# Four-layer image network: capsule routing, spline convolution, attention, final convolution

A Trainium2 kernel in Tile, and a series of changes to it. Each change is traced through the code, then its result is given.

The kernel runs four layers in sequence, with normalisation statistics between them, and keeps the intermediate images `x1`, `x2` and `x3` in DRAM. `layer0` handles 128 tiles of two image rows: GpSimd normalises the input, TensorE convolves and sums into PSUM, and ScalarE and VectorE carry out squash and routing. Its tile bodies are generators; a new one starts every `APART` turns, so the code of neighbouring tiles is interleaved. `layer1` forms spline bases and a SiLU branch for strips of 16 rows, `layer2` computes attention per image and channel, and `layer3` applies a 3x3 convolution with a residual. Every SBUF and PSUM buffer comes from a pool with a fixed number of slots per tag, and the framework derives the waits between conflicting accesses from the recorded reads and writes.

## The kernel

This version passes the check below.

~~~python
from contextlib import ExitStack
import numpy as np
import concourse.bass as bass
import concourse.tile as tile
from concourse import mybir
from concourse._compat import with_exitstack
F32 = mybir.dt.float32
AF = mybir.ActivationFunctionType
ALU = mybir.AluOpType
AX = mybir.AxisListType
PSUM = bass.MemoryType.PSUM
DRAM = bass.MemoryType.DRAM
B, C, H, W = 8, 16, 256, 256
P = 128
WP = W + 2
GRID_H = 0.4
EPS = 1e-5
APART = 5
_CONST = {}
def _consts():
    p = np.arange(P)
    hi, lo = p // 16, p % 16
    q = np.arange(64)
    sel = np.stack([a * 8 + hi[:, None] == q[None, :] for a in range(8)], 1)
    parts = {
        "ident": np.eye(P),
        "pair": 0.5 * (p[:, None] // 2 == p[None, :] // 2),
        "group": (lo[:, None] // 2 == lo[None, :] // 2) / 16.0,
        "same_lo": lo[:, None] == lo[None, :],
        "ones": np.ones((P, P)),
        "mean": np.full((P, P), 1.0 / P),
        "hi8": hi[:, None] == np.arange(8)[None, :],
        "row0": p[:, None] == np.arange(16)[None, :],
        "sel": sel.reshape(P, 8 * 64),
        "centre": -(hi[:, None] - 3.5),
    }
    at = 0
    cols = []
    for name, a in parts.items():
        a = np.asarray(a, np.float32)
        _CONST[name] = (at, a.shape[1])
        at += a.shape[1]
        cols.append(a)
    return np.ascontiguousarray(np.concatenate(cols, 1))
def _embedding():
    n = 256
    pos = np.arange(C * n, dtype=np.float32)[:, None]
    step = np.float32(-(np.log(10000.0) / n))
    div = np.exp(np.arange(0, n, 2, dtype=np.float32) * step).astype(np.float32)
    ang = (pos * div).astype(np.float32)
    emb = np.zeros((C * n, n), np.float32)
    emb[:, 0::2] = np.sin(ang)
    emb[:, 1::2] = np.cos(ang)
    emb = emb.reshape(C, 2, P, 2, 8, 16)
    return np.ascontiguousarray(emb.transpose(2, 1, 0, 4, 3, 5)).reshape(P, 2, C, n)
def _layout(w0, bw, sw, sc, bias, wq, bq, wk, bk, wv, bv, w3):
    w0 = w0.reshape(3, 3, C, P)
    l0 = np.zeros((4, 2, C, 2, 2, P), np.float32)
    for j in range(2):
        for kh in range(3):
            l0[j + kh, 0, :, j, 0] = w0[kh, 0]
            l0[j + kh, 1, :, j, 0] = w0[kh, 1]
            l0[j + kh, 0, :, j, 1] = w0[kh, 2]
    l0 = l0.reshape(P, 4 * P)
    sw = sw.transpose(4, 1, 2, 3, 0).reshape(P, 81 * C)
    sc = np.broadcast_to(sc.transpose(1, 2, 3, 0).reshape(1, C, 81 * C), (8, C, 81 * C)).reshape(P, 81 * C)
    bt = bw.transpose(1, 2, 3, 0).reshape(C, 9, 3, 3, C)
    main = np.zeros((8, C, 9, 3, 8, C), np.float32)
    halo = np.zeros((2, C, 9, 3, 8, C), np.float32)
    for ro in range(8):
        for dh in range(3):
            ri = ro + dh - 1
            if 0 <= ri < 8:
                main[ri, :, :, :, ro] = bt[:, :, dh]
            else:
                halo[int(ri == 8), :, :, :, ro] = bt[:, :, dh]
    main = main.reshape(P, 9 * 3 * P)
    halo = halo.reshape(32, 9 * 3 * P)
    b1 = np.tile(bias, 8).reshape(P, 1)
    qk = np.concatenate([wq.T, wk.T], 1).reshape(2, P, 512).transpose(1, 0, 2)
    v = wv.T.reshape(2, P, 256).transpose(1, 0, 2)
    bqk = np.broadcast_to(np.concatenate([bq, bk]), (P, 512))
    b2v = bv.reshape(2, P).T
    l3 = np.zeros((B, C, 9, B, C), np.float32)
    for dh in range(3):
        for dw in range(3):
            for b in range(B):
                l3[b, :, dh * 3 + dw, b] = w3[:, :, 2 - dh, 2 - dw].T
    l3 = l3.reshape(P, 9 * P)
    made = dict(l0=l0, sw=sw, sc=sc, main=main, halo=halo, b1=b1, qk=qk, v=v, bqk=bqk, b2v=b2v, l3=l3)
    return {k: np.ascontiguousarray(a, np.float32) for k, a in made.items()}
class _Net:
    def __init__(self, ctx, tc, d, out):
        self.tc, self.nc, self.d, self.out = tc, tc.nc, d, out
        self.const = ctx.enter_context(tc.tile_pool(name="const", bufs=1))
        self.dram = ctx.enter_context(tc.tile_pool(name="scratch", bufs=1, space=DRAM))
        nc = self.nc
        nc.scalar.preload_act_table_set("natural_log_exp_and_others")
        n = d["consts"].shape[1]
        ct = self.const.tile([P, n], F32, name="ct")
        nc.sync.dma_start(out=ct, in_=d["consts"])
        self.k = {name: ct[:, at : at + w] for name, (at, w) in _CONST.items()}
        self.x1 = self.dram.tile([B, 8, C, 32, W], F32, name="x1")
        self.x2 = [self.dram.tile([16, 8, C, 16, 2, 16], F32, name=f"x2_{b}") for b in range(B)]
        self.x3 = self.dram.tile([P, 2, 16, 8, W], F32, name="x3")
    def rstd(self, pool, var, name):
        nc = self.nc
        n = var.shape[1]
        v = pool.tile([P, n], F32, name=f"{name}_v")
        nc.vector.tensor_scalar(v, var, EPS, None, ALU.add)
        r = pool.tile([P, n], F32, name=f"{name}_r")
        nc.scalar.activation(r, v, AF.Ln)
        nc.scalar.activation(r, r, AF.Exp, scale=-0.5)
        t = pool.tile([P, n], F32, name=f"{name}_t")
        nc.vector.tensor_tensor(t, r, r, ALU.mult)
        nc.vector.tensor_tensor(t, t, v, ALU.mult)
        nc.vector.tensor_scalar(t, t, -0.5, 1.5, ALU.mult, ALU.add)
        nc.vector.tensor_tensor(r, r, t, ALU.mult)
        return r
    def combine(self, pool, psum, avg, mean, var, name):
        nc = self.nc
        n = mean.shape[1]
        ps = psum.tile([P, n], F32, name=f"{name}_pm", tag="gn")
        nc.tensor.matmul(ps, avg, mean, start=True, stop=True)
        m = pool.tile([P, n], F32, name=f"{name}_m")
        nc.vector.tensor_copy(m, ps)
        e = pool.tile([P, n], F32, name=f"{name}_e")
        nc.vector.tensor_tensor(e, mean, m, ALU.subtract)
        nc.vector.tensor_tensor(e, e, e, ALU.mult)
        nc.vector.tensor_tensor(e, e, var, ALU.add)
        ps2 = psum.tile([P, n], F32, name=f"{name}_pv", tag="gn")
        nc.tensor.matmul(ps2, avg, e, start=True, stop=True)
        return m, self.rstd(pool, ps2, name)
    def by_channel(self, pool, psum, m, r, name):
        nc = self.nc
        dg = pool.tile([P, 2, 8], F32, name=f"{name}_dg")
        nc.vector.tensor_scalar(dg[:, 0, :], self.k["hi8"], m, None, ALU.mult)
        nc.vector.tensor_scalar(dg[:, 1, :], self.k["hi8"], r, None, ALU.mult)
        ps = psum.tile([P, 2, 8], F32, name=f"{name}_pb", tag="gn")
        nc.tensor.matmul(ps, self.k["same_lo"], dg, start=True, stop=True)
        out = self.const.tile([P, 2, 8], F32, name=f"{name}_bc")
        nc.vector.tensor_copy(out, ps)
        return out
    def stats_bc(self, st, name):
        nc, tc = self.nc, self.tc
        with tc.tile_pool(name=f"{name}_sb", bufs=1) as pool, tc.tile_pool(
            name=f"{name}_ps", bufs=1, space=PSUM
        ) as psum:
            mv = pool.tile([P, 2], F32, name=f"{name}_mv")
            nc.vector.bn_aggr(mv, st.rearrange("p n s -> p (n s)"))
            m, r = self.combine(pool, psum, self.k["pair"], mv[:, 0:1], mv[:, 1:2], name)
            return self.by_channel(pool, psum, m, r, name)
    def stats0(self):
        nc, tc = self.nc, self.tc
        x = self.d["x"].rearrange("b c h w -> (b c) (h w)")
        n, cols = 16, 4096
        with tc.tile_pool(name="s0", bufs=3) as pool, tc.tile_pool(name="s0s", bufs=1) as one:
            st = one.tile([P, n * 8, 6], F32, name="st0")
            for i in range(n):
                t = pool.tile([P, cols], F32, name="xs")
                nc.sync.dma_start(out=t, in_=x[:, i * cols : (i + 1) * cols])
                for j in range(8):
                    nc.vector.bn_stats(st[:, i * 8 + j, :], t[:, j * 512 : (j + 1) * 512])
            return self.stats_bc(st, "g0")
    def squash(self, pool, psum, s, name):
        nc = self.nc
        sq = pool.tile([P, 512], F32, name="sq", tag="q_sq")
        nc.scalar.activation(sq, s, AF.Square)
        n2 = psum.tile([P, 512], F32, name="n2", tag="n2", bufs=2)
        nc.tensor.matmul(n2, self.k["same_lo"], sq, start=True, stop=True)
        nc.vector.tensor_scalar(sq, n2, 1e-18, None, ALU.max)
        f = pool.tile([P, 512], F32, name="f", tag="q_f")
        nc.scalar.activation(f, sq, AF.Ln)
        nc.scalar.activation(sq, sq, AF.Ln, bias=1.0)
        nc.vector.scalar_tensor_tensor(f, f, 0.5, sq, ALU.mult, ALU.subtract)
        nc.scalar.activation(f, f, AF.Exp)
        p = pool.tile([P, 512], F32, name=name, tag=f"q_{name}")
        nc.vector.tensor_tensor(p, s, f, ALU.mult)
        return p
    def route(self, pools, v, p, name):
        nc = self.nc
        big, small, psum = pools
        bc = p.unsqueeze(1).to_broadcast([P, 8, 512])
        pr = big.tile([P, 8, 512], F32, name="pr", tag="big")
        nc.vector.tensor_tensor(pr, v, bc, ALU.mult)
        pl = psum.tile([64, 512], F32, name="pl", tag="cv", bufs=3)
        sel = self.k["sel"].rearrange("p (a m) -> p a m", a=8)
        for a in range(8):
            nc.tensor.matmul(pl, sel[:, a, :], pr[:, a, :], start=a == 0, stop=a == 7)
        ls = small.tile([64, 512], F32, name="ls")
        nc.scalar.copy(ls, pl)
        yield
        lg = psum.tile([P, 4, 8, 8], F32, name="lg", tag="lg", bufs=2)
        for k in range(4):
            nc.tensor.transpose(
                lg[:, k].rearrange("p a b -> p (a b)"), ls[:, k * P : (k + 1) * P], self.k["ident"][:64, :64]
            )
        mx = small.tile([P, 4, 8], F32, name="mx")
        nc.vector.tensor_reduce(mx, lg.rearrange("p k a b -> p k b a"), AX.X, ALU.max)
        e = small.tile([P, 4, 8, 8], F32, name="e")
        nc.vector.tensor_tensor(e, lg, mx.unsqueeze(2).to_broadcast([P, 4, 8, 8]), ALU.subtract)
        nc.scalar.activation(e, e, AF.Exp)
        sm = small.tile([P, 4, 8], F32, name="sm")
        nc.vector.tensor_reduce(sm, e.rearrange("p k a b -> p k b a"), AX.X, ALU.add)
        nc.vector.reciprocal(sm, sm)
        nc.vector.tensor_tensor(e, e, sm.unsqueeze(2).to_broadcast([P, 4, 8, 8]), ALU.mult)
        rt = psum.tile([64, 512], F32, name="rt", tag="rt", bufs=1)
        for k in range(4):
            nc.tensor.transpose(
                rt[:, k * P : (k + 1) * P], e[:, k].rearrange("p a b -> p (a b)"), self.k["ident"]
            )
        rs = small.tile([64, 512], F32, name="rs")
        nc.scalar.copy(rs, rt)
        rd = self.dram.tile([8, 8, 512], F32, name="rd", bufs=3)
        nc.sync.dma_start(out=rd.rearrange("a b x -> (a b) x"), in_=rs)
        wv = big.tile([P, 8, 512], F32, name="wv", tag="big")
        for b in range(B):
            nc.sync.dma_start(
                out=wv[b * 16 : b * 16 + 16], in_=rd[:, b, :].unsqueeze(0).to_broadcast([16, 8, 512])
            )
        yield
        nc.vector.tensor_tensor(wv, wv, v, ALU.mult)
        nc.vector.tensor_tensor(wv[:, 0:4], wv[:, 0:4], wv[:, 4:8], ALU.add)
        nc.vector.tensor_tensor(wv[:, 0:2], wv[:, 0:2], wv[:, 2:4], ALU.add)
        s = small.tile([P, 512], F32, name=name)
        nc.vector.tensor_tensor(s, wv[:, 0], wv[:, 1], ALU.add)
        yield
        return s
    def layer0(self, bc, tiles=range(128)):
        nc, tc = self.nc, self.tc
        x = self.d["x"]
        xf = x.rearrange("b c h w -> (b c) (h w)")
        with ExitStack() as st:
            one = st.enter_context(tc.tile_pool(name="l0_one", bufs=1))
            io = st.enter_context(tc.tile_pool(name="l0_io", bufs=2))
            big = st.enter_context(tc.tile_pool(name="l0_big", bufs=3))
            small = st.enter_context(tc.tile_pool(name="l0_small", bufs=2))
            psum = st.enter_context(tc.tile_pool(name="l0_ps", bufs=1, space=PSUM))
            w = one.tile([P, 2, 2, P], F32, name="w0")
            nc.sync.dma_start(out=w.rearrange("p j k m -> p (j k m)"), in_=self.d["l0"])
            stats = self.const.tile([P, 128, 6], F32, name="st1")
            mean = bc[:, 0, :].unsqueeze(2)
            rstd = bc[:, 1, :].unsqueeze(2)
            ring = []
            for i in range(3):
                t = one.tile([P, 8, WP], F32, name=f"raw{i}")
                nc.vector.tensor_copy(t, mean.to_broadcast([P, 8, WP]))
                ring.append(t)
            def load(i):
                h = 2 * i
                raw = ring[i % 3]
                for r in range(4):
                    row = h - 1 + r
                    if not 0 <= row < H:
                        at = slice(r * 32, r * 32 + 32)
                        nc.vector.tensor_copy(raw[at], mean[at].to_broadcast([32, 8, WP]))
                        continue
                    for dx in range(2):
                        at = r * 32 + dx * 16
                        nc.sync.dma_start(
                            out=raw[at : at + 16, :, 1 - dx : 1 - dx + W],
                            in_=x[:, :, row, :].rearrange("a c w -> c a w"),
                        )
                res = io.tile([P, 512], F32, name="res", bufs=4)
                nc.sync.dma_start(out=res, in_=xf[:, h * W : h * W + 512])
                xn = io.tile([P, 8, WP], F32, name="xn")
                nc.gpsimd.tensor_tensor(xn, raw, mean.to_broadcast([P, 8, WP]), ALU.subtract)
                nc.gpsimd.tensor_tensor(xn, xn, rstd.to_broadcast([P, 8, WP]), ALU.mult)
                x4 = io.tile([P, 4, WP], F32, name="x4")
                nc.gpsimd.tensor_tensor(x4, xn[:, 0:4], xn[:, 4:8], ALU.add)
                nc.gpsimd.tensor_tensor(x4[:, 0:2], x4[:, 0:2], x4[:, 2:4], ALU.add)
                nc.gpsimd.tensor_tensor(x4[:, 0], x4[:, 0], x4[:, 1], ALU.add)
                return xn, x4, res
            tiles = list(tiles)
            loaded = {tiles[0]: load(tiles[0])}
            def one_tile(i):
                h = 2 * i
                if i + 1 in tiles:
                    loaded[i + 1] = load(i + 1)
                xn, x4, res = loaded.pop(i)
                v = big.tile([P, 8, 512], F32, name="v", bufs=2)
                for j in range(2):
                    for a in range(0, 8, 2):
                        cv = psum.tile([P, 2, W], F32, name="cv", tag="cv", bufs=3)
                        for k in range(2):
                            nc.tensor.matmul(
                                cv,
                                w[:, j, k, :],
                                xn[:, a : a + 2, 2 * k : 2 * k + W],
                                start=k == 0,
                                stop=k == 1,
                            )
                        nc.scalar.copy(v[:, a : a + 2, j * W : (j + 1) * W], cv)
                    yield
                ms = psum.tile([P, 2, W], F32, name="ms", tag="n2", bufs=2)
                for j in range(2):
                    for k in range(2):
                        nc.tensor.matmul(
                            ms[:, j],
                            w[:, j, k, :],
                            x4[:, 0, 2 * k : 2 * k + W],
                            start=k == 0,
                            stop=k == 1,
                        )
                s1 = small.tile([P, 512], F32, name="s1")
                nc.scalar.activation(s1, ms.rearrange("p j w -> p (j w)"), AF.Copy, scale=0.125)
                pools = (big, small, psum)
                p1 = self.squash(small, psum, s1, "p1")
                yield
                s2 = yield from self.route(pools, v, p1, "s2")
                p2 = self.squash(small, psum, s2, "p2")
                nc.vector.tensor_tensor(p2, p2, p1, ALU.add)
                yield
                s3 = yield from self.route(pools, v, p2, "s3")
                p3 = self.squash(small, psum, s3, "p3")
                y = io.tile([P, 512], F32, name="y")
                nc.vector.tensor_tensor(y, p3, res, ALU.add)
                nc.vector.bn_stats(stats[:, i, :], y)
                for b in range(B):
                    nc.sync.dma_start(
                        out=self.x1[b, h % 8 : h % 8 + 2, :, h // 8, :].rearrange("r c w -> c r w"),
                        in_=y[b * 16 : b * 16 + 16].rearrange("c (r w) -> c r w", r=2),
                    )
            going = []
            todo = list(tiles)
            turn = 0
            while todo or going:
                if todo and turn % APART == 0:
                    going.append(one_tile(todo.pop(0)))
                turn += 1
                going = [g for g in going if next(g, "end") != "end"]
            return stats
    def layer1(self, bc, images=range(B), strips=range(16)):
        nc, tc = self.nc, self.tc
        with ExitStack() as st:
            one = st.enter_context(tc.tile_pool(name="l1_one", bufs=1))
            tw = one.tile([P, 10, 3, 8, C], F32, name="tw")
            wm = one.tile([P, 3, P], F32, name="wm")
            wh = one.tile([32, 3, P], F32, name="wh")
            with tc.tile_pool(name="l1_w", bufs=1) as pool:
                sw = pool.tile([P, 9, 9 * C], F32, name="sw")
                nc.sync.dma_start(out=sw.rearrange("p m f -> p (m f)"), in_=self.d["sw"])
                sc = pool.tile([P, 9, 9 * C], F32, name="sc")
                nc.sync.dma_start(out=sc.rearrange("p m f -> p (m f)"), in_=self.d["sc"])
                main = pool.tile([P, 9, 3 * P], F32, name="main")
                nc.sync.dma_start(out=main.rearrange("p m f -> p (m f)"), in_=self.d["main"])
                halo = pool.tile([32, 9, 3 * P], F32, name="halo")
                nc.sync.dma_start(out=halo.rearrange("p m f -> p (m f)"), in_=self.d["halo"])
                nc.vector.tensor_tensor(sw, sw, sc, ALU.mult)
                ws = pool.tile([P, 3, 3, C], F32, name="ws")
                wf = ws.rearrange("p h w o -> p (h w o)")
                nc.vector.tensor_reduce(wf, sw.rearrange("p m f -> p f m"), AX.X, ALU.add)
                nc.vector.tensor_scalar(wf, wf, 1.0 / 6.0, None, ALU.mult)
                nc.vector.memset(tw, 0.0)
                for dh in range(3):
                    for ro in range(8):
                        nc.vector.tensor_copy(tw[:, ro + dh, :, ro, :], ws[:, dh])
                nc.vector.tensor_reduce(
                    wm.rearrange("p w m -> p (w m)"), main.rearrange("p m f -> p f m"), AX.X, ALU.add
                )
                nc.vector.tensor_reduce(
                    wh.rearrange("p w m -> p (w m)"), halo.rearrange("p m f -> p f m"), AX.X, ALU.add
                )
            io = st.enter_context(tc.tile_pool(name="l1_io", bufs=2))
            mid = st.enter_context(tc.tile_pool(name="l1_mid", bufs=2))
            psum = st.enter_context(tc.tile_pool(name="l1_ps", bufs=3, space=PSUM))
            b1 = one.tile([P, 1], F32, name="b1")
            nc.sync.dma_start(out=b1, in_=self.d["b1"])
            sd = one.tile([P, 8], F32, name="sd")
            nc.vector.tensor_scalar(sd, bc[:, 1, :], 1.0 / GRID_H, None, ALU.mult)
            bd = one.tile([P, 8], F32, name="bd")
            nc.vector.tensor_tensor(bd, bc[:, 0, :], sd, ALU.mult)
            nc.vector.tensor_scalar(bd, bd, -1.0, self.k["centre"], ALU.mult, ALU.add)
            def bases(pool, out, d):
                shape = list(d.shape)
                e2 = pool.tile(shape, F32, name="e2")
                nc.vector.tensor_scalar(e2, d, 2.0, 2.0, ALU.min, ALU.subtract)
                e1 = pool.tile(shape, F32, name="e1")
                nc.vector.tensor_scalar(e1, d, 1.0, 1.0, ALU.min, ALU.subtract)
                q = pool.tile(shape, F32, name="q")
                nc.scalar.activation(q, e2, AF.Square)
                nc.scalar.activation(d, e1, AF.Square, scale=2.0)
                nc.vector.tensor_tensor(q, q, e2, ALU.mult)
                nc.gpsimd.tensor_tensor(d, d, e1, ALU.mult)
                nc.vector.tensor_tensor(out, d, q, ALU.subtract)
            d0 = one.tile([P, 1], F32, name="d0")
            nc.scalar.activation(d0, self.k["centre"], AF.Abs)
            z0 = one.tile([P, 1], F32, name="z0")
            bases(one, z0, d0)
            zrow = one.tile([P, WP], F32, name="zrow")
            nc.vector.tensor_copy(zrow, z0.to_broadcast([P, WP]))
            ring = []
            for i in range(3):
                t = one.tile([P, 8, 2, WP], F32, name=f"bases{i}")
                for col in (0, WP - 1):
                    nc.vector.tensor_copy(
                        t[:, :, :, col : col + 1].rearrange("p r k o -> p (r k) o"),
                        z0.unsqueeze(1).to_broadcast([P, 16, 1]),
                    )
                ring.append(t)
            sring = []
            for i in range(2):
                s = one.tile([P, 2, WP], F32, name=f"silu{i}")
                nc.vector.memset(s, 0.0)
                hs = one.tile([32, 2, WP], F32, name=f"halo{i}")
                nc.vector.memset(hs, 0.0)
                sring.append((s, hs))
            stats = self.const.tile([P, 8, 16, 6], F32, name="st2")
            def silu(out, raw, b, n):
                z = io.tile([n, 2, W], F32, name=f"z{n}")
                nc.vector.tensor_scalar(z, raw, bc[:n, 0, b : b + 1], bc[:n, 1, b : b + 1], ALU.subtract, ALU.mult)
                g = io.tile([n, 2, W], F32, name=f"g{n}")
                nc.scalar.activation(g, z, AF.Sigmoid)
                nc.vector.tensor_tensor(out, z, g, ALU.mult)
            def spline_strip(b, j):
                t = ring[j % 3]
                for half in range(2):
                    rs = slice(half * 4, half * 4 + 4)
                    raw = io.tile([P, 4, 2, W], F32, name="rep")
                    for s in range(8):
                        nc.sync.dma_start(
                            out=raw[s * 16 : s * 16 + 16],
                            in_=self.x1[b, rs, :, 2 * j : 2 * j + 2, :].rearrange("r c k w -> c r k w"),
                        )
                    d = mid.tile([P, 4, 2, W], F32, name="d")
                    nc.scalar.activation(d, raw, AF.Abs, bias=bd[:, b : b + 1], scale=sd[:, b : b + 1])
                    bases(mid, t[:, rs, :, 1 : 1 + W], d)
            def conv_strip(b, j):
                cur = ring[j % 3]
                up = ring[(j - 1) % 3][:, 7, 1, :] if j else zrow
                down = ring[(j + 1) % 3][:, 0, 0, :] if j < 15 else zrow
                res = io.tile([P, 2, W], F32, name="res1")
                nc.sync.dma_start(
                    out=res, in_=self.x1[b, :, :, 2 * j : 2 * j + 2, :].rearrange("r c k w -> (r c) k w")
                )
                hr = io.tile([32, 2, W], F32, name="hr")
                if j in (0, 15):
                    nc.vector.tensor_copy(hr, bc[:32, 0, b : b + 1].unsqueeze(1).to_broadcast([32, 2, W]))
                k0 = int(j == 0)
                nc.sync.dma_start(out=hr[0:16, k0:], in_=self.x1[b, 7, :, 2 * j - 1 + k0 : 2 * j + 1, :])
                k1 = 2 - int(j == 15)
                nc.sync.dma_start(out=hr[16:32, :k1], in_=self.x1[b, 0, :, 2 * j + 1 : 2 * j + 1 + k1, :])
                s, hs = sring[j % 2]
                silu(s[:, :, 1 : 1 + W], res, b, P)
                silu(hs[:, :, 1 : 1 + W], hr, b, 32)
                ps = psum.tile([P, 2, W], F32, name="ps")
                first = True
                for rr in range(8):
                    for dx in range(3):
                        nc.tensor.matmul(
                            ps,
                            tw[:, rr + 1, dx].rearrange("p r o -> p (r o)"),
                            cur[:, rr, :, dx : dx + W],
                            start=first,
                            stop=False,
                        )
                        first = False
                for k, rr, src in ((0, 0, up), (1, 0, cur[:, 7, 0, :]), (0, 9, cur[:, 0, 1, :]), (1, 9, down)):
                    for dx in range(3):
                        nc.tensor.matmul(
                            ps[:, k],
                            tw[:, rr, dx].rearrange("p r o -> p (r o)"),
                            src[:, dx : dx + W],
                            start=False,
                            stop=False,
                        )
                for dx in range(3):
                    nc.tensor.matmul(ps, wh[:, dx, :], hs[:, :, dx : dx + W], start=False, stop=False)
                for dx in range(3):
                    nc.tensor.matmul(ps, wm[:, dx, :], s[:, :, dx : dx + W], start=False, stop=dx == 2)
                y = io.tile([P, 16, 2, 16], F32, name="y1")
                for k in range(2):
                    nc.vector.scalar_tensor_tensor(
                        y[:, :, k, :],
                        ps[:, k].rearrange("p (n j) -> p n j", j=16),
                        b1,
                        res[:, k].rearrange("p (n j) -> p n j", j=16),
                        ALU.add,
                        ALU.add,
                    )
                nc.vector.bn_stats(stats[:, b, j, :], y.rearrange("p n k j -> p (n k j)"))
                nc.sync.dma_start(
                    out=self.x2[b][j].rearrange("r c n k j -> (r c) (n k j)"),
                    in_=y.rearrange("p n k j -> p (n k j)"),
                )
            for b in images:
                spline_strip(b, 0)
                for j in strips:
                    if j < 15:
                        spline_strip(b, j + 1)
                    conv_strip(b, j)
            return stats
    def stats2(self, st):
        nc, tc = self.nc, self.tc
        with tc.tile_pool(name="g2_sb", bufs=1) as pool, tc.tile_pool(name="g2_ps", bufs=1, space=PSUM) as psum:
            mv = pool.tile([P, 2, 8], F32, name="g2_mv")
            for b in range(B):
                nc.vector.bn_aggr(mv[:, :, b], st[:, b].rearrange("p n s -> p (n s)"))
            m, r = self.combine(pool, psum, self.k["group"], mv[:, 0], mv[:, 1], "g2")
            dg = pool.tile([P, 2, 8, 16], F32, name="g2_dg")
            for i, t in enumerate((m, r)):
                nc.vector.tensor_tensor(
                    dg[:, i],
                    self.k["row0"].unsqueeze(1).to_broadcast([P, 8, 16]),
                    t.unsqueeze(2).to_broadcast([P, 8, 16]),
                    ALU.mult,
                )
            ps = psum.tile([P, 256], F32, name="g2_pb", tag="gn")
            nc.tensor.matmul(ps, self.k["ones"], dg.rearrange("p i b c -> p (i b c)"), start=True, stop=True)
            out = self.const.tile([P, 2, 8, 16], F32, name="g2_bc")
            nc.vector.tensor_copy(out.rearrange("p i b c -> p (i b c)"), ps)
            return out
    def layer2(self, bc, images=range(B), channels=range(C)):
        nc, tc = self.nc, self.tc
        with ExitStack() as st:
            one = st.enter_context(tc.tile_pool(name="l2_one", bufs=1))
            load = st.enter_context(tc.tile_pool(name="l2_load", bufs=2))
            mid = st.enter_context(tc.tile_pool(name="l2_mid", bufs=2))
            psum = st.enter_context(tc.tile_pool(name="l2_ps", bufs=2, space=PSUM))
            wqk = one.tile([P, 2, 512], F32, name="wqk")
            nc.sync.dma_start(out=wqk, in_=self.d["qk"])
            wv = one.tile([P, 2, 256], F32, name="wv2")
            nc.sync.dma_start(out=wv, in_=self.d["v"])
            bqk = one.tile([P, 512], F32, name="bqk")
            nc.sync.dma_start(out=bqk, in_=self.d["bqk"])
            bv = one.tile([P, 2], F32, name="bv")
            nc.sync.dma_start(out=bv, in_=self.d["b2v"])
            emb = one.tile([P, 2, C, 256], F32, name="emb")
            nc.sync.dma_start(out=emb, in_=self.d["emb"])
            stats = self.const.tile([P, P, 6], F32, name="st3")
            for b in images:
                x2 = self.x2[b]
                pt = load.tile([P, 2, 8, C, 32], F32, name="pt")
                for hn in range(16):
                    at = hn % 8 * 16
                    nc.sync.dma_start(
                        out=pt[at : at + 16, hn // 8].rearrange("n r c f -> n (r c) f"),
                        in_=x2[hn].rearrange("r c n k j -> n (r c) (k j)"),
                    )
                for c in channels:
                    if c % 8 == 0:
                        res = load.tile([P, 8, 16, 2, 16], F32, name="res2")
                        nc.sync.dma_start(
                            out=res.rearrange("p c n k j -> p (c n k j)"),
                            in_=x2[:, :, c : c + 8].rearrange("h r c n k j -> (h r) (c n k j)"),
                        )
                    self.attend(mid, psum, b, c, pt, res, emb, wqk, wv, bqk, bv, bc, stats)
            return stats
    def attend(self, mid, psum, b, c, pt, res, emb, wqk, wv, bqk, bv, bc, stats):
        nc = self.nc
        t = mid.tile([P, 2, 8, 32], F32, name="t")
        nc.vector.tensor_scalar(
            t, pt[:, :, :, c, :], bc[:, 0, b, c : c + 1], bc[:, 1, b, c : c + 1], ALU.subtract, ALU.mult
        )
        t = t.rearrange("p h r f -> p h (r f)")
        nc.gpsimd.tensor_tensor(t, t, emb[:, :, c, :], ALU.add)
        qk = mid.tile([P, 2, 512], F32, name="qk")
        for k in range(2):
            ps = psum.tile([P, 512], F32, name="pqk")
            for n in range(2):
                nc.tensor.matmul(ps, t[:, n, k * P : (k + 1) * P], wqk[:, n, :], start=n == 0, stop=n == 1)
            nc.vector.tensor_tensor(qk[:, k, :], ps, bqk, ALU.add)
        pv = psum.tile([P, 2, 256], F32, name="pv")
        vt = mid.tile([P, 2, 2, 2, 8, 8], F32, name="vt")
        for k in range(2):
            for n in range(2):
                nc.tensor.matmul(pv[:, k], wv[:, n, k * P : (k + 1) * P], t[:, n, :], start=n == 0, stop=n == 1)
        for k in range(2):
            src = pv[:, k].rearrange("p (r i o s) -> p o i r s", r=8, i=2, o=2)
            for o in range(2):
                nc.scalar.activation(vt[:, k, o], src[:, o], AF.Identity, bias=bv[:, k : k + 1])
        ps = psum.tile([P, 2, 256], F32, name="psc")
        for k in range(2):
            for n in range(2):
                nc.tensor.matmul(
                    ps[:, k],
                    qk[:, n, 256 + k * P : 256 + (k + 1) * P],
                    qk[:, n, 0:256],
                    start=n == 0,
                    stop=n == 1,
                )
        a = mid.tile([P, 2, 256], F32, name="a")
        nc.scalar.activation(a, ps, AF.Sigmoid, scale=1.0 / 16.0)
        po = psum.tile([P, 2, 256], F32, name="po")
        for o in range(2):
            for k in range(2):
                nc.tensor.matmul(
                    po[:, o], vt[:, k, o].rearrange("p i r s -> p (i r s)"), a[:, k, :], start=k == 0, stop=k == 1
                )
        y = mid.tile([P, 2, 16, 16], F32, name="y2", bufs=3)
        nc.vector.tensor_tensor(
            y,
            po.rearrange("p o (n j) -> p o n j", j=16),
            res[:, c % 8].rearrange("p n k j -> p k n j"),
            ALU.add,
        )
        y = y.rearrange("p o n j -> p o (n j)")
        i = b * C + c
        nc.vector.bn_stats(stats[:, i, :], y.rearrange("p o w -> p (o w)"))
        nc.sync.dma_start(out=self.x3[i].rearrange("k h r w -> (h r) k w"), in_=y)
    def stats3(self, st):
        nc, tc = self.nc, self.tc
        with tc.tile_pool(name="g3_sb", bufs=1) as pool, tc.tile_pool(name="g3_ps", bufs=1, space=PSUM) as psum:
            mv = pool.tile([P, 2, P], F32, name="g3_mv")
            for i in range(P):
                nc.vector.bn_aggr(mv[:, :, i], st[:, i])
            pm = psum.tile([P, P], F32, name="g3_pm0", tag="gn")
            nc.tensor.matmul(pm, self.k["mean"], mv[:, 0], start=True, stop=True)
            e = pool.tile([P, P], F32, name="g3_e0")
            nc.vector.tensor_tensor(e, mv[:, 0], pm, ALU.subtract)
            nc.vector.tensor_tensor(e, e, e, ALU.mult)
            nc.vector.tensor_tensor(e, e, mv[:, 1], ALU.add)
            own = pool.tile([P, 2], F32, name="g3_own")
            for i, a in enumerate((mv[:, 0], e)):
                pc = psum.tile([P, 1], F32, name="g3_pc", tag="gn")
                nc.tensor.matmul(pc, a, self.k["mean"][:, 0:1], start=True, stop=True)
                nc.vector.tensor_copy(own[:, i : i + 1], pc)
            m, r = self.combine(pool, psum, self.k["pair"], own[:, 0:1], own[:, 1:2], "g3")
            out = self.const.tile([P, 2], F32, name="g3_out")
            nc.vector.tensor_copy(out[:, 0:1], m)
            nc.vector.tensor_copy(out[:, 1:2], r)
            return out
    def layer3(self, mr, strips=range(16)):
        nc, tc = self.nc, self.tc
        out = self.out.rearrange("b c h w -> (b c) h w")
        with ExitStack() as st:
            one = st.enter_context(tc.tile_pool(name="l3_one", bufs=1))
            io = st.enter_context(tc.tile_pool(name="l3_io", bufs=2))
            psum = st.enter_context(tc.tile_pool(name="l3_ps", bufs=4, space=PSUM))
            w = one.tile([P, 9, P], F32, name="w3")
            nc.sync.dma_start(out=w.rearrange("p t m -> p (t m)"), in_=self.d["l3"])
            for hn in strips:
                xs = io.tile([P, 18, W], F32, name="x3s")
                nc.sync.dma_start(out=xs[:, 0, :], in_=self.x3[:, 1, (hn - 1) % 16, 7, :])
                nc.sync.dma_start(
                    out=xs[:, 1:17, :].rearrange("p (k r) w -> p k (r w)", k=2),
                    in_=self.x3[:, :, hn].rearrange("p k r w -> p k (r w)"),
                )
                nc.sync.dma_start(out=xs[:, 17, :], in_=self.x3[:, 0, (hn + 1) % 16, 0, :])
                xn = io.tile([P, 18, WP], F32, name="x3n")
                nc.vector.tensor_scalar(xn[:, :, 1 : 1 + W], xs, mr[:, 0:1], mr[:, 1:2], ALU.subtract, ALU.mult)
                nc.vector.tensor_copy(xn[:, :, 0:1], xn[:, :, W : W + 1])
                nc.vector.tensor_copy(xn[:, :, WP - 1 : WP], xn[:, :, 1:2])
                y = io.tile([P, 16, W], F32, name="y3")
                for r in range(0, 16, 2):
                    ps = psum.tile([P, 2, W], F32, name="p3s")
                    for tap in range(9):
                        dh, dw = tap // 3, tap % 3
                        nc.tensor.matmul(
                            ps,
                            w[:, tap, :],
                            xn[:, r + dh : r + dh + 2, dw : dw + W],
                            start=tap == 0,
                            stop=tap == 8,
                        )
                    nc.vector.tensor_tensor(y[:, r : r + 2, :], ps, xs[:, r + 1 : r + 3, :], ALU.add)
                nc.sync.dma_start(out=out[:, hn * 16 : hn * 16 + 16, :], in_=y)
@with_exitstack
def net_kernel(ctx: ExitStack, tc: tile.TileContext, d: dict, out: bass.AP):
    net = _Net(ctx, tc, d, out)
    st = net.layer0(net.stats0())
    st = net.layer1(net.stats_bc(st, "g1"))
    st = net.layer2(net.stats2(st))
    net.layer3(net.stats3(st))
def _arrays(
    x,
    L0_conv_weights,
    L1_conv_base_weight,
    L1_conv_spline_weight,
    L1_conv_spline_scaler,
    L1_conv_bias_weight,
    L2_conv_Wq,
    L2_conv_bq,
    L2_conv_Wk,
    L2_conv_bk,
    L2_conv_Wv,
    L2_conv_bv,
    L3_conv_weight,
):
    made = _layout(
        *map(
            np.asarray,
            (
                L0_conv_weights,
                L1_conv_base_weight,
                L1_conv_spline_weight,
                L1_conv_spline_scaler,
                L1_conv_bias_weight,
                L2_conv_Wq,
                L2_conv_bq,
                L2_conv_Wk,
                L2_conv_bk,
                L2_conv_Wv,
                L2_conv_bv,
                L3_conv_weight,
            ),
        )
    )
    return {"x": np.ascontiguousarray(x), "consts": _consts(), "emb": _embedding(), **made}
def kernel(**inputs):
    import concourse.bacc as bacc
    from concourse.bass_utils import run_bass_kernel_spmd
    nc = bacc.Bacc("TRN2", target_bir_lowering=False, num_devices=1)
    arrays, d = {}, {}
    for name, a in _arrays(**inputs).items():
        arrays[f"in_{name}_dram"] = a
        d[name] = nc.dram_tensor(f"in_{name}_dram", a.shape, F32, kind="ExternalInput").ap()
    out = nc.dram_tensor("out_0_dram", (B, C, H, W), F32, kind="ExternalOutput").ap()
    with tile.TileContext(nc) as tc:
        net_kernel(tc, d, out)
    r = run_bass_kernel_spmd(nc, [arrays], core_ids=[0])
    return r.results[0]["out_0_dram"]
~~~

## The check

Each version is built for the chip and then run in the instruction-level simulator with its race detector on. The run must end, and the outputs must be finite and agree with the reference within bounds. A version can fail by a data race (a PSUM bank conflict among them), a semaphore race, a deadlock, NaN or inf, wrong values, a read of memory that it has not written, or a refusal by the build. The simulator fills memory that was never written with NaN and refuses most reads of bytes that still belong to an earlier tile. Tile gives a tile its slot at its first write; tiles of one tag take their slots in the order in which the code first writes them, while other ready work may be reordered; a deadlock over slots is found when the kernel is built.

## Change 1, to the kernel above

~~~diff
--- before.py
+++ after.py
@@ -22,6 +22,9 @@
     hi, lo = p // 16, p % 16
     q = np.arange(64)
     sel = np.stack([a * 8 + hi[:, None] == q[None, :] for a in range(8)], 1)
+    fold = np.stack([k * 16 + lo[:, None] == q[None, :] for k in range(4)], 1)
+    unfold = np.zeros((P, 4, P), np.float32)
+    unfold[:64] = fold.transpose(2, 1, 0)
     parts = {
         "ident": np.eye(P),
         "pair": 0.5 * (p[:, None] // 2 == p[None, :] // 2),
@@ -31,6 +34,8 @@
         "mean": np.full((P, P), 1.0 / P),
         "hi8": hi[:, None] == np.arange(8)[None, :],
         "row0": p[:, None] == np.arange(16)[None, :],
+        "fold": fold.reshape(P, 4 * 64),
+        "unfold": unfold.reshape(P, 4 * P),
         "sel": sel.reshape(P, 8 * 64),
         "centre": -(hi[:, None] - 3.5),
     }
@@ -166,16 +171,28 @@
         nc = self.nc
         sq = pool.tile([P, 512], F32, name="sq", tag="q_sq")
         nc.scalar.activation(sq, s, AF.Square)
-        n2 = psum.tile([P, 512], F32, name="n2", tag="n2", bufs=2)
-        nc.tensor.matmul(n2, self.k["same_lo"], sq, start=True, stop=True)
-        nc.vector.tensor_scalar(sq, n2, 1e-18, None, ALU.max)
-        f = pool.tile([P, 512], F32, name="f", tag="q_f")
-        nc.scalar.activation(f, sq, AF.Ln)
-        nc.scalar.activation(sq, sq, AF.Ln, bias=1.0)
-        nc.vector.scalar_tensor_tensor(f, f, 0.5, sq, ALU.mult, ALU.subtract)
-        nc.scalar.activation(f, f, AF.Exp)
+        n2 = psum.tile([64, P], F32, name="n2", tag="n2", bufs=2)
+        fold = self.k["fold"].rearrange("p (k m) -> p k m", k=4)
+        for k in range(4):
+            nc.tensor.matmul(n2, fold[:, k, :], sq[:, k * P : (k + 1) * P], start=k == 0, stop=k == 3)
+        m = pool.tile([64, P], F32, name="m", tag="q_m")
+        nc.vector.tensor_scalar(m, n2, 1e-18, None, ALU.max)
+        f = pool.tile([64, P], F32, name="f", tag="q_f")
+        nc.scalar.activation(f, m, AF.Ln)
+        nc.scalar.activation(f, f, AF.Exp, scale=0.5)
+        r = pool.tile([64, P], F32, name="r", tag="q_r")
+        nc.vector.reciprocal(r, f)
+        nc.vector.tensor_tensor(r, r, m, ALU.mult)
+        nc.vector.tensor_tensor(f, f, r, ALU.add)
+        nc.vector.tensor_scalar(m, m, 2.0, 2.0, ALU.mult, ALU.add)
+        nc.vector.reciprocal(m, m)
+        nc.vector.tensor_tensor(f, f, m, ALU.mult)
+        fb = psum.tile([P, 512], F32, name="fb", tag="n2", bufs=2)
+        unfold = self.k["unfold"].rearrange("p (k m) -> p k m", k=4)
+        for k in range(4):
+            nc.tensor.matmul(fb[:, k * P : (k + 1) * P], unfold[:64, k, :], f, start=True, stop=True)
         p = pool.tile([P, 512], F32, name=name, tag=f"q_{name}")
-        nc.vector.tensor_tensor(p, s, f, ALU.mult)
+        nc.vector.tensor_tensor(p, s, fb, ALU.mult)
         return p
     def route(self, pools, v, p, name):
         nc = self.nc
@@ -261,7 +278,7 @@
                             out=raw[at : at + 16, :, 1 - dx : 1 - dx + W],
                             in_=x[:, :, row, :].rearrange("a c w -> c a w"),
                         )
-                res = io.tile([P, 512], F32, name="res", bufs=4)
+                res = io.tile([P, 512], F32, name="res")
                 nc.sync.dma_start(out=res, in_=xf[:, h * W : h * W + 512])
                 xn = io.tile([P, 8, WP], F32, name="xn")
                 nc.gpsimd.tensor_tensor(xn, raw, mean.to_broadcast([P, 8, WP]), ALU.subtract)
~~~

The change computes the norm factor in `squash` on a folded [64, 128] layout, spreads it back through `unfold` matmuls, replaces the log form with reciprocals, and gives `res` the pool's two slots. Two things are to be checked: whether the interleaved tiles can all finish with two `res` slots, and whether `fold` and `unfold` return each capsule's factor to its own partitions and columns.

A tile generator has ten `yield`s: two in the `j` loop, one after `p1`, three per `route`, one after `p2`. With `APART = 5`, tile i occupies turns 5i to 5i+10. Its `res` is read only by the addition forming `y`, at turn 5i+10. `load` for tile i+2 runs at turn 5i+5, in tile i+1's first segment, so its `res` DMA waits for that addition. The addition depends on work of tiles up to i+1 written before it. None of that reads the waiting `res`, and `xn` comes from `raw`. No circle closes.

`fold[p, k, q]` is 1 where q equals 16k + lo. Four accumulating matmuls put the sum for lo and columns 128k to 128k+127 into row 16k+lo of `n2`. `unfold[q, k, p]` is the transpose, so `fb[p, 128k+c]` equals `f[16k+lo, c]`, each capsule's own factor.

The value is (s + m/s) / (2m + 2) with s near sqrt(m), which is sqrt(m)/(1 + m). `n2` is read into `m` before `fb` is written, so two slots of tag `n2` suffice.

Verdict: it passes the check.

Result: the version passed the check.

## Change 2, to the kernel above

~~~diff
--- before.py
+++ after.py
@@ -21,7 +21,9 @@
     p = np.arange(P)
     hi, lo = p // 16, p % 16
     q = np.arange(64)
-    sel = np.stack([a * 8 + hi[:, None] == q[None, :] for a in range(8)], 1)
+    sel = np.zeros((P, 8, P), np.float32)
+    for a in range(8):
+        sel[:64, a] = q[:, None] == a * 8 + hi[None, :]
     parts = {
         "ident": np.eye(P),
         "pair": 0.5 * (p[:, None] // 2 == p[None, :] // 2),
@@ -31,7 +33,7 @@
         "mean": np.full((P, P), 1.0 / P),
         "hi8": hi[:, None] == np.arange(8)[None, :],
         "row0": p[:, None] == np.arange(16)[None, :],
-        "sel": sel.reshape(P, 8 * 64),
+        "sel": sel.reshape(P, 8 * P),
         "centre": -(hi[:, None] - 3.5),
     }
     at = 0
@@ -168,11 +170,14 @@
         nc.scalar.activation(sq, s, AF.Square)
         n2 = psum.tile([P, 512], F32, name="n2", tag="n2", bufs=2)
         nc.tensor.matmul(n2, self.k["same_lo"], sq, start=True, stop=True)
-        nc.vector.tensor_scalar(sq, n2, 1e-18, None, ALU.max)
+        nn = pool.tile([P, 512], F32, name="nn", tag="q_nn")
+        nc.vector.tensor_scalar(nn, n2, 1e-18, None, ALU.max)
+        l1 = pool.tile([P, 512], F32, name="l1", tag="q_l1")
+        nc.scalar.activation(l1, nn, AF.Ln)
+        l2 = pool.tile([P, 512], F32, name="l2", tag="q_l2")
+        nc.scalar.activation(l2, nn, AF.Ln, bias=1.0)
         f = pool.tile([P, 512], F32, name="f", tag="q_f")
-        nc.scalar.activation(f, sq, AF.Ln)
-        nc.scalar.activation(sq, sq, AF.Ln, bias=1.0)
-        nc.vector.scalar_tensor_tensor(f, f, 0.5, sq, ALU.mult, ALU.subtract)
+        nc.vector.scalar_tensor_tensor(f, l1, 0.5, l2, ALU.mult, ALU.subtract)
         nc.scalar.activation(f, f, AF.Exp)
         p = pool.tile([P, 512], F32, name=name, tag=f"q_{name}")
         nc.vector.tensor_tensor(p, s, f, ALU.mult)
@@ -183,18 +188,13 @@
         bc = p.unsqueeze(1).to_broadcast([P, 8, 512])
         pr = big.tile([P, 8, 512], F32, name="pr", tag="big")
         nc.vector.tensor_tensor(pr, v, bc, ALU.mult)
-        pl = psum.tile([64, 512], F32, name="pl", tag="cv", bufs=3)
-        sel = self.k["sel"].rearrange("p (a m) -> p a m", a=8)
-        for a in range(8):
-            nc.tensor.matmul(pl, sel[:, a, :], pr[:, a, :], start=a == 0, stop=a == 7)
-        ls = small.tile([64, 512], F32, name="ls")
-        nc.scalar.copy(ls, pl)
-        yield
         lg = psum.tile([P, 4, 8, 8], F32, name="lg", tag="lg", bufs=2)
         for k in range(4):
-            nc.tensor.transpose(
-                lg[:, k].rearrange("p a b -> p (a b)"), ls[:, k * P : (k + 1) * P], self.k["ident"][:64, :64]
-            )
+            for a in range(8):
+                nc.tensor.matmul(
+                    lg[:, k, a, :], pr[:, a, k * P : (k + 1) * P], self.k["hi8"], start=True, stop=True
+                )
+        yield
         mx = small.tile([P, 4, 8], F32, name="mx")
         nc.vector.tensor_reduce(mx, lg.rearrange("p k a b -> p k b a"), AX.X, ALU.max)
         e = small.tile([P, 4, 8, 8], F32, name="e")
@@ -246,7 +246,7 @@
                 t = one.tile([P, 8, WP], F32, name=f"raw{i}")
                 nc.vector.tensor_copy(t, mean.to_broadcast([P, 8, WP]))
                 ring.append(t)
-            def load(i):
+            def one_tile(i):
                 h = 2 * i
                 raw = ring[i % 3]
                 for r in range(4):
@@ -261,7 +261,7 @@
                             out=raw[at : at + 16, :, 1 - dx : 1 - dx + W],
                             in_=x[:, :, row, :].rearrange("a c w -> c a w"),
                         )
-                res = io.tile([P, 512], F32, name="res", bufs=4)
+                res = io.tile([P, 512], F32, name="res")
                 nc.sync.dma_start(out=res, in_=xf[:, h * W : h * W + 512])
                 xn = io.tile([P, 8, WP], F32, name="xn")
                 nc.gpsimd.tensor_tensor(xn, raw, mean.to_broadcast([P, 8, WP]), ALU.subtract)
@@ -270,14 +270,6 @@
                 nc.gpsimd.tensor_tensor(x4, xn[:, 0:4], xn[:, 4:8], ALU.add)
                 nc.gpsimd.tensor_tensor(x4[:, 0:2], x4[:, 0:2], x4[:, 2:4], ALU.add)
                 nc.gpsimd.tensor_tensor(x4[:, 0], x4[:, 0], x4[:, 1], ALU.add)
-                return xn, x4, res
-            tiles = list(tiles)
-            loaded = {tiles[0]: load(tiles[0])}
-            def one_tile(i):
-                h = 2 * i
-                if i + 1 in tiles:
-                    loaded[i + 1] = load(i + 1)
-                xn, x4, res = loaded.pop(i)
                 v = big.tile([P, 8, 512], F32, name="v", bufs=2)
                 for j in range(2):
                     for a in range(0, 8, 2):
@@ -387,7 +379,7 @@
             nc.scalar.activation(d0, self.k["centre"], AF.Abs)
             z0 = one.tile([P, 1], F32, name="z0")
             bases(one, z0, d0)
-            zrow = one.tile([P, WP], F32, name="zrow")
+            zrow = one.tile([P, W + 2], F32, name="zrow")
             nc.vector.tensor_copy(zrow, z0.to_broadcast([P, WP]))
             ring = []
             for i in range(3):
~~~

The change computes the routing logits directly into `lg` with `hi8` matmuls, gives `squash` separate temporaries, folds `load` into `one_tile`, and leaves `res` two slots. Two things are to be checked: whether `res` and `xn` in two slots serve every tile in flight without a deadlock, and whether the 32 matmuls into one `lg` bank leave each logit where the softmax reads it.

`one_tile` now contains the loads and still has ten `yield`s: two in the `j` loop, one after `p1`, three in each `route`, one after `p2`. With `APART = 5`, tile i runs at turns 5i to 5i+10. Tile i+2 starts at turn 5i+10, and `going` runs tile i's last segment before it. The addition that reads `res` of tile i thus precedes the DMA into `res` of tile i+2. `xn` of tile i is last read by the convolutions and the `x4` addition, by turn 5i+1. Two slots serve both tags, because every release comes earlier in the code than the write that needs it.

Each logit matmul writes eight columns, `lg[:, k, a, :]`; 32 of them fill 256 fp32 columns, 1 KiB of one bank. Each has `start=True`, which per the Trainium skill, "PSUM — Partial Sum Buffer", clears the written bits of the bank and not its data. No column is written twice, so earlier logits stay. Element [x, k, a, b] sums `pr[p, a, 128k+x]` over the 16 partitions with hi = b, the layout that `mx` reduces over a.

Verdict: it passes the check.

Result: the version passed the check.

## Change 3, on top of change 1

~~~diff
--- before.py
+++ after.py
@@ -278,7 +278,7 @@
                             out=raw[at : at + 16, :, 1 - dx : 1 - dx + W],
                             in_=x[:, :, row, :].rearrange("a c w -> c a w"),
                         )
-                res = io.tile([P, 512], F32, name="res")
+                res = io.tile([P, 512], F32, name="res", bufs=4)
                 nc.sync.dma_start(out=res, in_=xf[:, h * W : h * W + 512])
                 xn = io.tile([P, 8, WP], F32, name="xn")
                 nc.gpsimd.tensor_tensor(xn, raw, mean.to_broadcast([P, 8, WP]), ALU.subtract)
@@ -404,7 +404,7 @@
             nc.scalar.activation(d0, self.k["centre"], AF.Abs)
             z0 = one.tile([P, 1], F32, name="z0")
             bases(one, z0, d0)
-            zrow = one.tile([P, WP], F32, name="zrow")
+            zrow = one.tile([P, W + 2], F32, name="zrow")
             nc.vector.tensor_copy(zrow, z0.to_broadcast([P, WP]))
             ring = []
             for i in range(3):
@@ -433,7 +433,7 @@
                 t = ring[j % 3]
                 for half in range(2):
                     rs = slice(half * 4, half * 4 + 4)
-                    raw = io.tile([P, 4, 2, W], F32, name="rep")
+                    raw = io.tile([P, 4, 2, W], F32, name="rep", bufs=3)
                     for s in range(8):
                         nc.sync.dma_start(
                             out=raw[s * 16 : s * 16 + 16],
~~~

The change gives `res` four slots in `layer0`, gives `rep` three slots in `layer1`, and writes the width of `zrow` as `W + 2`. Two things are to be checked: whether the pools of `layer1` together with `const` fit an SBUF partition with a third `rep` slot, and whether those of `layer0` fit with four `res` slots.

In `layer1` four SBUF pools are open together. `const` holds `ct`, now 2073 columns or 8292 B, three statistics tiles of 3072 B and `g2_bc` of 1024 B: 18,532 B. `l1_one` holds `tw` 15,360 B, `wm` and `wh` 3072 B, three `bases` of 16,512 B, four silu and halo tiles of 2064 B and `zrow` 1032 B: 77,256 B. `l1_io` has seven tags of 2048 B in two slots, 28,672 B, and `rep` at three slots of 8192 B: 53,248 B.

`l1_mid` needs `d`, `e2`, `e1` and `q` at 8192 B in two slots, 65,536 B. The sum is 214,572 B before padding and the smallest tiles. The Trainium skill, "SBUF — State Buffer", leaves about 208 KiB, 212,992 B. `l1_mid`, the last SBUF pool opened, has no room.

`layer0` opens and closes its pools earlier. With `l0_one` 26,816 B, `l0_io` 37,056 B including four `res`, `l0_big` 81,920 B and `l0_small` 42,496 B, it comes to 206,820 B with `const`, which fits. The build therefore stops in `layer1`.

Verdict: the build refuses it.

Result: the version was refused by the build.

~~~text
ValueError: Not enough space for pool "l1_mid" with 64 kb per partition, max_allocated=0 in MemoryType.SB. There was 61.78125 kb per partition left
  Pool allocated at kernel.py:382
  line 727, in kernel: net_kernel(tc, d, out)
~~~

## Change 4, on top of change 2

~~~diff
--- before.py
+++ after.py
@@ -211,16 +211,14 @@
             )
         rs = small.tile([64, 512], F32, name="rs")
         nc.scalar.copy(rs, rt)
-        rd = self.dram.tile([8, 8, 512], F32, name="rd", bufs=3)
-        nc.sync.dma_start(out=rd.rearrange("a b x -> (a b) x"), in_=rs)
+        yield
         wv = big.tile([P, 8, 512], F32, name="wv", tag="big")
-        for b in range(B):
-            nc.sync.dma_start(
-                out=wv[b * 16 : b * 16 + 16], in_=rd[:, b, :].unsqueeze(0).to_broadcast([16, 8, 512])
-            )
-        yield
-        nc.vector.tensor_tensor(wv, wv, v, ALU.mult)
-        nc.vector.tensor_tensor(wv[:, 0:4], wv[:, 0:4], wv[:, 4:8], ALU.add)
+        sel = self.k["sel"].rearrange("p (a m) -> p a m", a=8)
+        for a in range(8):
+            rb = psum.tile([P, 512], F32, name="rb", tag="cv", bufs=3)
+            nc.tensor.matmul(rb, sel[:64, a, :], rs, start=True, stop=True)
+            nc.vector.tensor_tensor(wv[:, a, :], v[:, a, :], rb, ALU.mult)
+        nc.gpsimd.tensor_tensor(wv[:, 0:4], wv[:, 0:4], wv[:, 4:8], ALU.add)
         nc.vector.tensor_tensor(wv[:, 0:2], wv[:, 0:2], wv[:, 2:4], ALU.add)
         s = small.tile([P, 512], F32, name=name)
         nc.vector.tensor_tensor(s, wv[:, 0], wv[:, 1], ALU.add)
@@ -379,7 +377,7 @@
             nc.scalar.activation(d0, self.k["centre"], AF.Abs)
             z0 = one.tile([P, 1], F32, name="z0")
             bases(one, z0, d0)
-            zrow = one.tile([P, W + 2], F32, name="zrow")
+            zrow = one.tile([P, WP], F32, name="zrow")
             nc.vector.tensor_copy(zrow, z0.to_broadcast([P, WP]))
             ring = []
             for i in range(3):
~~~

The change replaces the DRAM round trip through `rd` by `sel` matmuls that broadcast `rs` into PSUM tiles `rb`, and moves one addition on `wv` to GpSimd. Two things are to be checked: whether `sel[:64, a, :]` picks for each partition the row of `rs` that holds its weight, and whether `rb` can share the three `cv` slots across interleaved tiles without a deadlock.

`rt` holds the transposed weights, so row a*8+b of `rs` is the weight of slice a for image b. `sel[q, a, p]` is 1 where q equals a*8 + hi. The matmul with `sel[:64, a, :]` as stationary operand therefore gives `rb[p, x]` = `rs[a*8+hi, x]`. Partition p belongs to image hi = p // 16, so it receives its own weight, and one `rb` of 512 fp32 is one bank.

Tag `cv` has three slots for eight `cv` and sixteen `rb` tiles per `layer0` tile. Each is filled by its matmuls and emptied by the next statement, `nc.scalar.copy` or the multiply into `wv`, with no `yield` between. The copy needs a slot of `v`: tile i-2 last reads its `v` at turn 5i-1, before tile i starts at 5i. The multiply needs a `big` slot, and each `pr` and `wv` is last read in the segment that writes it. Every release precedes the write that needs it.

The GpSimd addition touches only `wv` in SBUF, and the recorded accesses order it between the VectorE steps.

Verdict: it passes the check.

Result: the version passed the check.

## Change 5, on top of change 4

~~~diff
--- before.py
+++ after.py
@@ -15,7 +15,7 @@
 WP = W + 2
 GRID_H = 0.4
 EPS = 1e-5
-APART = 5
+APART = 7
 _CONST = {}
 def _consts():
     p = np.arange(P)
@@ -97,7 +97,6 @@
         self.const = ctx.enter_context(tc.tile_pool(name="const", bufs=1))
         self.dram = ctx.enter_context(tc.tile_pool(name="scratch", bufs=1, space=DRAM))
         nc = self.nc
-        nc.scalar.preload_act_table_set("natural_log_exp_and_others")
         n = d["consts"].shape[1]
         ct = self.const.tile([P, n], F32, name="ct")
         nc.sync.dma_start(out=ct, in_=d["consts"])
@@ -110,9 +109,10 @@
         n = var.shape[1]
         v = pool.tile([P, n], F32, name=f"{name}_v")
         nc.vector.tensor_scalar(v, var, EPS, None, ALU.add)
+        s = pool.tile([P, n], F32, name=f"{name}_s")
+        nc.scalar.activation(s, v, AF.Sqrt)
         r = pool.tile([P, n], F32, name=f"{name}_r")
-        nc.scalar.activation(r, v, AF.Ln)
-        nc.scalar.activation(r, r, AF.Exp, scale=-0.5)
+        nc.vector.reciprocal(r, s)
         t = pool.tile([P, n], F32, name=f"{name}_t")
         nc.vector.tensor_tensor(t, r, r, ALU.mult)
         nc.vector.tensor_tensor(t, t, v, ALU.mult)
@@ -228,6 +228,7 @@
         nc, tc = self.nc, self.tc
         x = self.d["x"]
         xf = x.rearrange("b c h w -> (b c) (h w)")
+        nc.scalar.preload_act_table_set("natural_log_exp_and_others")
         with ExitStack() as st:
             one = st.enter_context(tc.tile_pool(name="l0_one", bufs=1))
             io = st.enter_context(tc.tile_pool(name="l0_io", bufs=2))
@@ -377,7 +378,7 @@
             nc.scalar.activation(d0, self.k["centre"], AF.Abs)
             z0 = one.tile([P, 1], F32, name="z0")
             bases(one, z0, d0)
-            zrow = one.tile([P, WP], F32, name="zrow")
+            zrow = one.tile([P, W + 2], F32, name="zrow")
             nc.vector.tensor_copy(zrow, z0.to_broadcast([P, WP]))
             ring = []
             for i in range(3):
@@ -406,7 +407,7 @@
                 t = ring[j % 3]
                 for half in range(2):
                     rs = slice(half * 4, half * 4 + 4)
-                    raw = io.tile([P, 4, 2, W], F32, name="rep")
+                    raw = io.tile([P, 4, 2, W], F32, name="rep", bufs=3)
                     for s in range(8):
                         nc.sync.dma_start(
                             out=raw[s * 16 : s * 16 + 16],
~~~

The change sets `APART` to 7, computes `rstd` through `Sqrt` and a reciprocal, moves the table preload into `layer0`, and gives `rep` three slots. Two things are to be checked: whether the pools of `layer1` together with `const` fit an SBUF partition with a third `rep` slot, and whether every activation, `Sqrt` included, runs with its own table set loaded.

`raw = io.tile([P, 4, 2, W], F32, name="rep", bufs=3)` takes three slots of 8192 B. Seven other `l1_io` tags hold two slots of 2048 B, so the pool needs 53,248 B. `const` carries `ct` of 1817 columns, 7268 B, three statistics tiles of 3072 B and `g2_bc` of 1024 B: 17,508 B. `l1_one` needs 77,256 B for `tw`, `wm`, `wh`, three `bases`, the silu and halo tiles and `zrow`. `l1_mid` asks for four tags of 8192 B in two slots, 65,536 B.

These add up to 213,548 B, without padding and the smallest tiles. A partition offers about 212,800 B. `l1_mid` is opened last and does not fit.

`stats0` runs `Sqrt` before the preload in `layer0`, and the later statistics run it after. The Trainium skill, "ScalarE: Activation LUTs", says that a back-end pass puts a load before every activation needing one; `Sigmoid` in `layer1` already relies on that. This place holds. With `APART = 7`, tile i+2 starts at turn 7i+14, after tile i ends at 7i+10. The build stops at the pools of `layer1`.

Verdict: the build refuses it.

Result: the version was refused by the build.

~~~text
ValueError: Not enough space for pool "l1_mid" with 64 kb per partition, max_allocated=0 in MemoryType.SB. There was 62.78125 kb per partition left
  Pool allocated at kernel.py:356
  line 701, in kernel: net_kernel(tc, d, out)
~~~

## Change 6, on top of change 4

~~~diff
--- before.py
+++ after.py
@@ -259,7 +259,7 @@
                             out=raw[at : at + 16, :, 1 - dx : 1 - dx + W],
                             in_=x[:, :, row, :].rearrange("a c w -> c a w"),
                         )
-                res = io.tile([P, 512], F32, name="res")
+                res = io.tile([P, 512], F32, name="res", bufs=4)
                 nc.sync.dma_start(out=res, in_=xf[:, h * W : h * W + 512])
                 xn = io.tile([P, 8, WP], F32, name="xn")
                 nc.gpsimd.tensor_tensor(xn, raw, mean.to_broadcast([P, 8, WP]), ALU.subtract)
@@ -377,7 +377,7 @@
             nc.scalar.activation(d0, self.k["centre"], AF.Abs)
             z0 = one.tile([P, 1], F32, name="z0")
             bases(one, z0, d0)
-            zrow = one.tile([P, WP], F32, name="zrow")
+            zrow = one.tile([P, W + 2], F32, name="zrow")
             nc.vector.tensor_copy(zrow, z0.to_broadcast([P, WP]))
             ring = []
             for i in range(3):
~~~

The change gives `res` four slots in `layer0` instead of the pool's two and writes the width of `zrow` as `W + 2`. Two things are to be checked: whether the pools of `layer0` together with `const` fit an SBUF partition with the two added `res` slots, and whether each tile's `res` keeps its data until the addition that forms `y`.

`res` is a [P, 512] fp32 tile, 2048 B per slot, so four slots take 8192 B of `l0_io`. With `xn` at 16,512 B, `x4` at 8256 B and `y` at 4096 B, that pool needs 37,056 B. `l0_one` holds `w0` and three `raw` tiles, 26,816 B. `l0_big` holds two `v` and three `big` slots of 16,384 B, 81,920 B. `const` holds at least 17,508 B: `ct` of 1817 columns, three statistics tiles and `g2_bc`.

`l0_small` has twelve tags of 2048 B: `s1`, `q_sq`, `q_nn`, `q_l1`, `q_l2`, `q_f`, `q_p1`, `q_p2`, `q_p3`, `rs`, `s2` and `s3`. With `e`, `mx` and `sm` that is 25,856 B, doubled to 51,712 B. The total is 215,012 B against about 208 KiB, so `l0_small`, the last SBUF pool of `layer0`, cannot be placed.

The second place is sound. Slot reuse pairs tile i with tile i+4, which starts at turn 5i+20, while the addition forming `y` of tile i stands at turn 5i+10. The width `W + 2` equals `WP`. The build fails on space alone.

Verdict: the build refuses it.

Result: the version was refused by the build.

~~~text
ValueError: Not enough space for pool "l0_small" with 50.5 kb per partition, max_allocated=0 in MemoryType.SB. There was 48.1875 kb per partition left
  Pool allocated at kernel.py:235
  line 700, in kernel: net_kernel(tc, d, out)
~~~

## Change 7, on top of change 4

~~~diff
--- before.py
+++ after.py
@@ -15,7 +15,6 @@
 WP = W + 2
 GRID_H = 0.4
 EPS = 1e-5
-APART = 5
 _CONST = {}
 def _consts():
     p = np.arange(P)
@@ -97,7 +96,6 @@
         self.const = ctx.enter_context(tc.tile_pool(name="const", bufs=1))
         self.dram = ctx.enter_context(tc.tile_pool(name="scratch", bufs=1, space=DRAM))
         nc = self.nc
-        nc.scalar.preload_act_table_set("natural_log_exp_and_others")
         n = d["consts"].shape[1]
         ct = self.const.tile([P, n], F32, name="ct")
         nc.sync.dma_start(out=ct, in_=d["consts"])
@@ -110,9 +108,10 @@
         n = var.shape[1]
         v = pool.tile([P, n], F32, name=f"{name}_v")
         nc.vector.tensor_scalar(v, var, EPS, None, ALU.add)
+        s = pool.tile([P, n], F32, name=f"{name}_s")
+        nc.scalar.activation(s, v, AF.Sqrt)
         r = pool.tile([P, n], F32, name=f"{name}_r")
-        nc.scalar.activation(r, v, AF.Ln)
-        nc.scalar.activation(r, r, AF.Exp, scale=-0.5)
+        nc.vector.reciprocal(r, s)
         t = pool.tile([P, n], F32, name=f"{name}_t")
         nc.vector.tensor_tensor(t, r, r, ALU.mult)
         nc.vector.tensor_tensor(t, t, v, ALU.mult)
@@ -168,7 +167,7 @@
         nc = self.nc
         sq = pool.tile([P, 512], F32, name="sq", tag="q_sq")
         nc.scalar.activation(sq, s, AF.Square)
-        n2 = psum.tile([P, 512], F32, name="n2", tag="n2", bufs=2)
+        n2 = psum.tile([P, 512], F32, name="n2", tag="n2")
         nc.tensor.matmul(n2, self.k["same_lo"], sq, start=True, stop=True)
         nn = pool.tile([P, 512], F32, name="nn", tag="q_nn")
         nc.vector.tensor_scalar(nn, n2, 1e-18, None, ALU.max)
@@ -188,13 +187,12 @@
         bc = p.unsqueeze(1).to_broadcast([P, 8, 512])
         pr = big.tile([P, 8, 512], F32, name="pr", tag="big")
         nc.vector.tensor_tensor(pr, v, bc, ALU.mult)
-        lg = psum.tile([P, 4, 8, 8], F32, name="lg", tag="lg", bufs=2)
+        lg = psum.tile([P, 4, 8, 8], F32, name="lg", tag="lg", bufs=1)
         for k in range(4):
             for a in range(8):
                 nc.tensor.matmul(
                     lg[:, k, a, :], pr[:, a, k * P : (k + 1) * P], self.k["hi8"], start=True, stop=True
                 )
-        yield
         mx = small.tile([P, 4, 8], F32, name="mx")
         nc.vector.tensor_reduce(mx, lg.rearrange("p k a b -> p k b a"), AX.X, ALU.max)
         e = small.tile([P, 4, 8, 8], F32, name="e")
@@ -211,23 +209,22 @@
             )
         rs = small.tile([64, 512], F32, name="rs")
         nc.scalar.copy(rs, rt)
-        yield
         wv = big.tile([P, 8, 512], F32, name="wv", tag="big")
         sel = self.k["sel"].rearrange("p (a m) -> p a m", a=8)
         for a in range(8):
-            rb = psum.tile([P, 512], F32, name="rb", tag="cv", bufs=3)
+            rb = psum.tile([P, 512], F32, name="rb", tag="rb", bufs=2)
             nc.tensor.matmul(rb, sel[:64, a, :], rs, start=True, stop=True)
             nc.vector.tensor_tensor(wv[:, a, :], v[:, a, :], rb, ALU.mult)
         nc.gpsimd.tensor_tensor(wv[:, 0:4], wv[:, 0:4], wv[:, 4:8], ALU.add)
         nc.vector.tensor_tensor(wv[:, 0:2], wv[:, 0:2], wv[:, 2:4], ALU.add)
         s = small.tile([P, 512], F32, name=name)
         nc.vector.tensor_tensor(s, wv[:, 0], wv[:, 1], ALU.add)
-        yield
         return s
     def layer0(self, bc, tiles=range(128)):
         nc, tc = self.nc, self.tc
         x = self.d["x"]
         xf = x.rearrange("b c h w -> (b c) (h w)")
+        nc.scalar.preload_act_table_set("natural_log_exp_and_others")
         with ExitStack() as st:
             one = st.enter_context(tc.tile_pool(name="l0_one", bufs=1))
             io = st.enter_context(tc.tile_pool(name="l0_io", bufs=2))
@@ -244,7 +241,7 @@
                 t = one.tile([P, 8, WP], F32, name=f"raw{i}")
                 nc.vector.tensor_copy(t, mean.to_broadcast([P, 8, WP]))
                 ring.append(t)
-            def one_tile(i):
+            for i in tiles:
                 h = 2 * i
                 raw = ring[i % 3]
                 for r in range(4):
@@ -271,7 +268,7 @@
                 v = big.tile([P, 8, 512], F32, name="v", bufs=2)
                 for j in range(2):
                     for a in range(0, 8, 2):
-                        cv = psum.tile([P, 2, W], F32, name="cv", tag="cv", bufs=3)
+                        cv = psum.tile([P, 2, W], F32, name="cv", bufs=2)
                         for k in range(2):
                             nc.tensor.matmul(
                                 cv,
@@ -281,8 +278,7 @@
                                 stop=k == 1,
                             )
                         nc.scalar.copy(v[:, a : a + 2, j * W : (j + 1) * W], cv)
-                    yield
-                ms = psum.tile([P, 2, W], F32, name="ms", tag="n2", bufs=2)
+                ms = psum.tile([P, 2, W], F32, name="ms")
                 for j in range(2):
                     for k in range(2):
                         nc.tensor.matmul(
@@ -296,12 +292,10 @@
                 nc.scalar.activation(s1, ms.rearrange("p j w -> p (j w)"), AF.Copy, scale=0.125)
                 pools = (big, small, psum)
                 p1 = self.squash(small, psum, s1, "p1")
-                yield
-                s2 = yield from self.route(pools, v, p1, "s2")
+                s2 = self.route(pools, v, p1, "s2")
                 p2 = self.squash(small, psum, s2, "p2")
                 nc.vector.tensor_tensor(p2, p2, p1, ALU.add)
-                yield
-                s3 = yield from self.route(pools, v, p2, "s3")
+                s3 = self.route(pools, v, p2, "s3")
                 p3 = self.squash(small, psum, s3, "p3")
                 y = io.tile([P, 512], F32, name="y")
                 nc.vector.tensor_tensor(y, p3, res, ALU.add)
@@ -311,14 +305,6 @@
                         out=self.x1[b, h % 8 : h % 8 + 2, :, h // 8, :].rearrange("r c w -> c r w"),
                         in_=y[b * 16 : b * 16 + 16].rearrange("c (r w) -> c r w", r=2),
                     )
-            going = []
-            todo = list(tiles)
-            turn = 0
-            while todo or going:
-                if todo and turn % APART == 0:
-                    going.append(one_tile(todo.pop(0)))
-                turn += 1
-                going = [g for g in going if next(g, "end") != "end"]
             return stats
     def layer1(self, bc, images=range(B), strips=range(16)):
         nc, tc = self.nc, self.tc
@@ -377,7 +363,7 @@
             nc.scalar.activation(d0, self.k["centre"], AF.Abs)
             z0 = one.tile([P, 1], F32, name="z0")
             bases(one, z0, d0)
-            zrow = one.tile([P, WP], F32, name="zrow")
+            zrow = one.tile([P, W + 2], F32, name="zrow")
             nc.vector.tensor_copy(zrow, z0.to_broadcast([P, WP]))
             ring = []
             for i in range(3):
~~~

The change turns the interleaved generators of `layer0` into a plain loop, regroups its PSUM tags, and computes `rstd` through `Sqrt` with the table preload moved into `layer0`. Two things are to be checked: whether the new PSUM tags fit the eight banks and cannot deadlock with single slots for `n2`, `lg` and `ms`, and whether every activation, `Sqrt` included, runs with its own table set loaded.

The PSUM tags of `layer0` are `n2`, `lg`, `rt` and `ms` with one slot each, and `rb` and `cv` with two each: eight banks, all there are. Every `yield` in `route` and in the tile body is gone, so both run as plain code. `ms` is emptied by the `AF.Copy` activation, `n2` by the maximum into `nn`, `lg` by the subtraction into `e`, `rt` by the copy into `rs`. Each of these readers stands before the next first write of its tag. Each `cv` and `rb` is read by the statement after its matmuls. The code's own order is thus a complete schedule, and no slot can be waited for in a circle.

`net.layer0(net.stats0())` evaluates `stats0` first, so its `Sqrt` comes before the preload, and `Sqrt` returns in the later statistics. The build puts a table load before every activation that needs one; `Sigmoid` in `layer1` and `layer2` already depends on it. `layer0` itself uses `Ln` and `Exp`, both in the preloaded set, plus `Square` and `Copy`. The reciprocal of `s` is 1/sqrt(v), which the remaining lines of `rstd` refine.

Verdict: it passes the check.

Result: the version passed the check.
